# Gated cross-attention, then top-two expert feed-forward with layer normalization

A Trainium2 kernel in raw Bass, and a series of changes to it. Each change is traced through the code, then its result is given.

The first phase runs 32 pairs of batches through normalization, attention, a tanh gate and a router, and stores one record per token in DRAM. A middle step ranks tokens by their ordered pair of experts and places them in 120 tiles of 128 tokens. The second phase treats the tiles as 60 units of two: Pool gathers records into an eight-slot `tok`, PE applies two expert layers with up-projection weights that ACT copies, DVE mixes and normalizes, and Pool scatters the rows. `skewed` staggers the stages on each engine by lags, with a static prologue, a hardware loop and a static tail. Counting semaphores order the engines, and also order an engine against its own earlier instructions.

## The inputs

The reference program's inputs, by name, type and shape:

~~~text
x: float32 [64, 128, 128]
ctx_1024: float32 [64, 77, 128]
L0_xattn_q_w: float32 [128, 128]
L0_xattn_k_w: float32 [128, 128]
L0_xattn_norm_w: float32 [128]
L0_xattn_gate_w: float32 [128, 128]
L0_xattn_gate_b: float32 [128]
L0_ffn_gate_W: float32 [128, 8]
L0_ffn_gate_b: float32 [8]
L0_ffn_W1: float32 [8, 128, 256]
L0_ffn_b1: float32 [8, 256]
L0_ffn_W2: float32 [8, 256, 128]
L0_ffn_b2: float32 [8, 128]
L0_ffn_ln_gamma: float32 [128]
L0_ffn_ln_beta: float32 [128]
~~~

## The kernel

This version passes the check below. Parts that the changes do not touch are left out, as marked.

~~~python
from contextlib import ExitStack
import concourse.bass as bass
from concourse import mybir
F32 = mybir.dt.float32
BF16 = mybir.dt.bfloat16
U32 = mybir.dt.uint32
I32 = mybir.dt.int32
ALU = mybir.AluOpType
ACT = mybir.ActivationFunctionType
AX_X = mybir.AxisListType.X
B, S, D = 64, 128, 128
SC = 77
E, H = 8, 256
HH = H // 128
G = 2
NP = B // G
CODES = E * E
TILES = 120
T = S + SC
REC = 2 * D + 2
BC = E * D // 128 + 1
EPS_LN, EPS_RMS = 1e-5, 1e-6
NEG = -1.0e30
UNROLL = 4
TG = 2
UNITS = TILES // TG
BG = 4
PD = 4
RING = 8
ROWS = 4
SKIPPED = 1.0e6
UP = H + HH
WE = UP + HH * D
def skewed(engine, count, unroll, lags, body):
    last = max(lags)
    first = -(-last // unroll) * unroll
    for i in range(first):
        body(i, i % unroll, [l for l in lags if i >= l])
    end = first + (count - first) // unroll * unroll
    with engine.Fori(first // unroll, end // unroll) as turn:
        for k in range(unroll):
            body(turn * unroll + k, k, lags)
    for i in range(end, count + last):
        body(i, i % unroll, [l for l in lags if 0 <= i - l < count])
def free(engine, semaphore, per, unit, depth):
    if isinstance(unit, int) and unit < depth:
        return
    engine.wait_ge(semaphore, (unit - (depth - 1)) * per)
def program(nc, x, ctx, q_w, k_w, norm_w, gate_w, gate_b, router_w, router_b, W1, b1, W2, b2,
            gamma, beta, out):
    stack = ExitStack()
    with stack:
        def sb(name, shape, dt=F32):
            return stack.enter_context(nc.sbuf_tensor(name, shape, dt))
        def sem(name):
            return stack.enter_context(nc.semaphore(name))
        out_rows = out.rearrange("b s d -> (b s) d")
        records = nc.dram_tensor("records", [B * S, REC], F32).ap()
# ... lines 59 to 155 left out
        scatter_at = sb("scatter_at", [128, TILES], U32)
        gather_now = sb("gather_now", [128, RING * TG], U32)
        scatter_now = sb("scatter_now", [128, RING * TG], U32)
        tok = sb("tok", [128, RING, TG, REC])
        w_up1 = sb("w_up1", [128, 2, TG, UP])
        w_up2 = sb("w_up2", [128, 2, TG, UP])
        h1t = sb("h1t", [128, 2, TG, 128])
        hid1 = sb("hid1", [128, 2, TG, HH, 128])
        boost = sb("boost", [128, 2, TG, D])
        mixed = sb("mixed", [128, 2, TG, D])
        boostt = sb("boostt", [128, 2, TG, 128])
        hid2 = sb("hid2", [128, 2, TG, HH, 128])
        z = sb("z", [128, 2, TG, D])
        statsz = sb("statsz", [128, 2, TG, 6])
        mvz = sb("mvz", [128, 2, TG, 2])
        varz = sb("varz", [128, 2, TG])
        scalez = sb("scalez", [128, 2, TG])
        y = sb("y", [128, TG, D])
        row_out = sb("row_out", [128, ROWS, TG, D])
        def bank(name):
            return stack.enter_context(nc.psum_tensor(name, [128, 512], F32))
        bT, bC, bL, bP, bZ, bO, bH, bR = [bank(f"bank{n}") for n in range(8)]
        s_w, s_bias, s_norm_w, s_qkg = sem("weights_in"), sem("biases_in"), sem("norm_weight_in"), sem("qkg_in")
        lg_ready, weight1_ready = sem("lg_ready"), sem("weight1_ready")
        s_we = sem("experts_in")
        s_c = sem("constants")
        s_setup_pe = sem("setup_pe")
        s_setup_act = sem("setup_act")
        x_ready = [sem(f"x_ready{k}") for k in range(4)]
        stored = [sem(f"record_stored{k}") for k in range(4)]
        stats_ready, mv_ready, var_ready = sem("stats_ready"), sem("mv_ready"), sem("var_ready")
        scales_ready, shift_ready, xh_ready = sem("scales_ready"), sem("shift_ready"), sem("xh_ready")
        tokens_normed, vw_ready, tokens_transposed = sem("tokens_normed"), sem("vw_ready"), sem("tokens_transposed")
        tT_ready, scoremix_done, gate_done = sem("tT_ready"), sem("scoremix_done"), sem("gate_done")
        cA_ready, tanh_ready, scores_done = sem("cA_ready"), sem("tanh_ready"), sem("scores_done")
        max_ready, prob_ready, prob_transposed = sem("max_ready"), sem("prob_ready"), sem("prob_transposed")
# ... lines 192 to 229 left out
        SETUP_LOADS = 2 * G + 2
        parts = nc.dram_tensor("bias_parts", [3, 128 * BC], BF16).ap()
        BIAS = ((0, E * D // 128), (E * D // 128, 1))
        @block.sync
        def _(sp):
            def load(i, k):
                if not (isinstance(i, int) and i < 4):
                    sp.wait_ge(xh_ready, i - 3)
                    sp.wait_ge(attended, i - 3)
                sp.dma_start(x_in[:, k, :, :], x_v[i]).then_inc(x_ready[k], 16)
                sp.dma_start(c_in[:, k, :, :], c_v[i]).then_inc(x_ready[k], 16)
# ... lines 241 to 257 left out
            for (at, n), dst in zip(BIAS, (b2s[:, :, :].rearrange("t e d -> t (e d)"), gbs[:, :])):
                sp.dma_start(dst, parts[:, 128 * at:128 * (at + n)]).then_inc(s_bin, 16)
            def body(i, k, live):
                if 0 in live and not (isinstance(i, int) and i < 2):
                    load(i, k)
                if isinstance(i, int) and i == 4:
                    for e in range(E):
# ... lines 265 to 267 left out
                        sp.dma_start(We[:, e, H:UP], b1[e].rearrange("(s p) -> p s", p=128),
                                     allow_slow_non_contiguous=True).then_inc(s_we, 16)
                if 7 in live:
                    q, r = i - 7, (k - 7) % 4
# ... lines 272 to 279 left out
        def _(pool):
# ... lines 281 to 304 left out
            def body(i, k, live):
# ... lines 306 to 311 left out
                if 0 in live:
                    q, b = i, k % 2
                    pool.wait_ge(var_ready, q + 1)
                    pool.tensor_tensor(scale[:, b].rearrange("p a g -> p (a g)"),
                                       var_ab[:, b].rearrange("p a g -> p (a g)"),
                                       minus_half[:, :], ALU.pow).then_inc(scales_ready, 1)
                if 3 in live:
                    q, r, b = i - 3, (k - 3) % 4, (k - 3) % 2
                    pool.wait_ge(gated_ready, q + 1)
                    pool.tensor_tensor(x1[:, b, :, :], gated[:, b, :, :], xh[:, r, :, :], ALU.add).then_inc(x1_ready, 1)
                    if isinstance(q, int) and q == 0:
                        pool.wait_ge(s_w, 16 * SETUP_LOADS)
                    pool.wait_ge(x1_ready, q + 1)
                    if not (isinstance(q, int) and q < 4):
                        pool.wait_ge(stored[r], (q - r) * 4)
                    pool.tensor_tensor(rec[:, r, :, D:2 * D], x1[:, b, :, :], beta_bc[:, :, :], ALU.add).then_inc(x1b_ready, 1)
                    pool.wait_ge(var1_ready, q + 1)
                    pool.tensor_tensor(scale1[:, b, :], var1[:, b, :], minus_half[:, 0:G], ALU.pow).then_inc(scale1_ready, 1)
            skewed(pool, NP, UNROLL, [0, 1, 3], body)
            pool.wait_ge(B_idx, 1)
            for r in range(4):
                pool.wait_ge(stored[r], 16 * (NP // 4))
            def unit(i, k, live):
                if 6 in live:
                    u, b = i - 6, k % 2
                    pool.wait_ge(varz_ready, u + 1)
                    pool.tensor_tensor(scalez[:, b, :], varz[:, b, :], minus_half[:, 0:TG], ALU.pow).then_inc(scalez_ready, 1)
                if 7 in live:
                    u, b = i - 7, (k - 7) % ROWS
                    pool.wait_ge(rows_ready, u + 1)
                    pool.nop(nofuse=True)
                    for g in range(TG):
                        n = (k - 7) % RING * TG + g
                        pool.indirect_dma_start(out_rows, bass.IndirectOffsetOnAxis(ap=scatter_now[:, n:n + 1], axis=0),
                                                row_out[:, b, g, :], None, bounds_check=B * S - 1, oob_is_err=False
                                                ).then_inc(scattered[b * TG + g], 16)
                if 1 in live:
                    u, r = i - 1, (k - 1) % RING
                    pool.wait_ge(gather_cols, u + 1)
                    free(pool, rows_ready, 1, u, RING)
                    pool.nop(nofuse=True)
                    for g in range(TG):
                        n = r * TG + g
                        pool.indirect_dma_start(tok[:, r, g, :], None, records,
                                                bass.IndirectOffsetOnAxis(ap=gather_now[:, n:n + 1], axis=0)
                                                ).then_inc(gathered[n], 16)
            skewed(pool, UNITS, RING, [1, 6, 7], unit)
            for n in range(ROWS * TG):
                pool.wait_ge(scattered[n], 16 * (UNITS // ROWS))
        @block.tensor
        def _(pe):
            pe.wait_ge(s_c, 2)
            pe.matmul(bR[:, 0:G * CODES], ones_h[:, :], zeros_h[:, :], start=True, stop=False, skip_group_check=True)
            pe.wait_ge(s_qkg, 48)
            pe.matmul(bL[:, 0:128], qw[:, :], kw[:, :], start=True, stop=True)
            pe.transpose(bL[:, 128:256], gw[:, :], ident[:, :]).then_inc(s_setup_pe, 1)
            def body(i, k, live):
                first = isinstance(i, int)
                if 1 in live:
                    q, r = i - 1, (k - 1) % 4
                    pe.wait_ge(x_ready[r], (q - r) * 8 + 32)
                    for g in range(G):
                        pe.transpose(bC[:, g * SC:(g + 1) * SC], c_in[:, r, g, :], ident[0:SC, 0:SC])
                    pe.wait_ge(tokens_normed, q + 1)
                    for g in range(G):
                        pe.transpose(bT[:, (G + g) * S:(G + g + 1) * S], h0_half[:, r, g, :], ident[:, :])
                    pe.wait_ge(vw_ready, q + 1)
                    for g in range(G):
                        mm = pe.transpose(bT[:, g * S:(g + 1) * S], vw[:, r, g, :], ident[:, :])
                    mm.then_inc(tokens_transposed, 1)
                if 4 in live:
                    q, r = i - 4, k % 4
                    pe.wait_ge(h1_ready, q + 1)
                    for g in range(G):
                        mm = pe.transpose(bH[:, g * S:(g + 1) * S], rec[:, r, g, 0:D], ident[:, :])
                    mm.then_inc(h1_transposed, 1)
                if 2 in live:
                    q, b = i - 2, k % 2
                    if first and q == 0:
                        pe.wait_ge(s_bin, 32)
                    for g in range(G):
                        pe.matmul(bZ[:, g * D:(g + 1) * D], tT[:, b, 1, g, :], gwT[:, :], start=True, stop=False)
                        mm = pe.matmul(bZ[:, g * D:(g + 1) * D], ones_h[0:3, :], gbs[:, :], start=False, stop=True)
                    mm.then_inc(gate_done, 1)
                if 1 in live:
                    q, b = i - 1, (k - 1) % 2
                    if first and q == 0:
                        pe.wait_ge(s_setup_act, 1)
                    pe.wait_ge(tT_ready, q + 1)
                    pe.matmul(bC[:, G * SC:G * SC + G * S], score_m[:, :],
                              tT[:, b, 0, :, :].rearrange("p g s -> p (g s)"), start=True, stop=True).then_inc(scoremix_done, 1)
                if 2 in live:
                    q, b = i - 2, k % 2
                    pe.wait_ge(prob_ready, q + 1)
                    for g in range(G):
                        pe.transpose(bP[:, g * S:(g + 1) * S], prob[:, b, g, 0:S], ident[:, :])
                        mm = pe.transpose(bP[0:SC, (G + g) * S:(G + g + 1) * S], prob[:, b, g, S:T], ident[:, :])
                    mm.then_inc(prob_transposed, 1)
                if 1 in live:
                    q, b = i - 1, (k - 1) % 2
                    pe.wait_ge(cA_ready, q + 1)
                    for g in range(G):
                        A = cA[:, b, G * SC + g * S:G * SC + (g + 1) * S]
                        o = g * 256
                        pe.matmul(bL[:, o:o + S], A, tT[:, b, 0, g, :], start=True, stop=False)
                        pe.matmul(bL[:, o:o + S], ident_h[:, :], mask_h[:, :], start=False, stop=True)
                        mm = pe.matmul(bL[:, o + S:o + T], A, cA[:, b, g * SC:(g + 1) * SC], start=True, stop=True)
                    mm.then_inc(scores_done, 1)
                if 2 in live:
                    q, r, b = i - 2, (k - 2) % 4, k % 2
                    free(pe, diff_ready, 1, q, 1)
                    pe.wait_ge(pT_ready, q + 1)
                    for g in range(G):
                        pe.matmul(bO[:, g * D:(g + 1) * D], pTs[:, b, g, :], vw[:, r, g, :], start=True, stop=False)
                        mm = pe.matmul(bO[:, g * D:(g + 1) * D], pTc[:, b, g, :], c_in[:, r, g, :], start=False, stop=True)
                    mm.then_inc(attended, 1)
                if 6 in live:
                    q = i - 6
# ... lines 430 to 433 left out
                    pe.matmul(bR[:, 0:CODES], ones_h[:, :], pair_hot[:, CODES:2 * CODES], start=False, stop=False,
                              skip_group_check=True).then_inc(rank_base_done, 1)
                if 5 in live:
                    q = i - 5
# ... lines 438 to 441 left out
                    pe.matmul(bR[:, CODES:2 * CODES], ones_h[:, :], pair_hot[:, 0:CODES], start=False, stop=False,
                              skip_group_check=True).then_inc(rank_done, 1)
                if 4 in live:
                    q, b = i - 4, k % 2
                    pe.wait_ge(h1T_ready, q + 1)
                    for g in range(G):
                        mm = pe.matmul(bO[:, G * D + g * E:G * D + (g + 1) * E], h1T[:, b, g, :], rw[:, :],
                                       start=True, stop=True)
                    mm.then_inc(router_done, 1)
            skewed(pe, NP, UNROLL, [1, 2, 4, 5, 6], body)
            pe.wait_ge(diff_ready, NP)
            def group(i, k):
                pe.wait_ge(B_place, i + 1)
                pe.wait_ge(B_place_act, i + 1)
                for n in range(BG):
                    first, last = (isinstance(i, int) and i == at and n == at * (BG - 1) // (B // BG - 1)
                                   for at in (0, B // BG - 1))
                    mm = pe.matmul(bO[:, 0:TILES], is_place[:, k, n, :], is_tile[:, k, n, :], start=first, stop=last,
                                   skip_group_check=True)
                mm.then_inc(B_free, 1)
            for i in range(PD):
                group(i, i)
# ... lines 464 to 468 left out
            pe.wait_ge(B_col, 1)
            pe.matmul(bP[0:1, 0:128], tile_code[:, :], ident[:, :], start=True, stop=True).then_inc(B_row, 1)
            pe.wait_ge(s_we, 16 * 3 * E)
            pe.wait_ge(B_rowdone, 1)
            registers = [pe.alloc_register(f"pe_expert{n}") for n in range(2 * TG)]
            def up(dst, w, xt):
                for s in range(HH):
                    mm = pe.matmul(dst[:, s * 128:(s + 1) * 128], w[:, s * 128:(s + 1) * 128], xt, start=True, stop=True)
                return mm
            def down(dst, hT, e):
                for s in range(HH):
                    pe.matmul(dst, hT[:, s, :], We[:, bass.ds(e, 1), UP + s * D:UP + (s + 1) * D], start=s == 0, stop=False)
                return pe.matmul(dst, ones_h[0:3, :], b2s[:, bass.ds(e, 1), :], start=False, stop=True)
            def unit(i, k, live):
                pe.load(registers, plan[0:1, bass.ds(i, 1), 2:4, :].rearrange("p u n g -> p (u n g)"))
                e = [pe.snap(r, min_val=0, max_val=E - 1) for r in registers]
                if 3 in live:
                    u, r = i - 3, (k - 3) % RING
                    for g in range(TG):
                        pe.wait_ge(gathered[r * TG + g], (u - r) * (16 // RING) + 16)
                        mm = pe.transpose(bT[:, g * 128:(g + 1) * 128], tok[:, r, g, 0:D], ident[:, :])
                    mm.then_inc(records_transposed, 1)
                if 4 in live:
                    u, b = i - 4, (k - 4) % 2
                    free(pe, mixed_ready, 1, u, 1)
                    pe.wait_ge(hid1_ready, u + 1)
                    for g in range(TG):
                        mm = down(bP[:, g * D:(g + 1) * D], hid1[:, b, g], e[g])
                    mm.then_inc(out1_done, 1)
                if 3 in live:
                    u, b = i - 3, (k - 3) % 2
                    pe.wait_ge(recordsT_ready, u + 1)
                    for g in range(TG):
                        mm = up(bC[:, g * H:(g + 1) * H], w_up1[:, b, g, :], h1t[:, b, g, :])
                    mm.then_inc(up1_done, 1)
                if 4 in live:
                    u, b = i - 4, (k - 4) % 2
                    pe.wait_ge(boost_ready, u + 1)
                    for g in range(TG):
                        mm = pe.transpose(bZ[:, g * 128:(g + 1) * 128], boost[:, b, g, :], ident[:, :])
                    mm.then_inc(boostT_done, 1)
                if 5 in live:
                    u, b = i - 5, (k - 5) % 2
                    free(pe, z_ready, TG, u, 1)
                    pe.wait_ge(hid2_ready, u + 1)
                    for g in range(TG):
                        mm = down(bR[:, g * D:(g + 1) * D], hid2[:, b, g], e[TG + g])
                    mm.then_inc(out2_done, 1)
                if 4 in live:
                    u, b = i - 4, (k - 4) % 2
                    pe.wait_ge(boostT_ready, u + 1)
                    for g in range(TG):
                        mm = up(bO[:, g * H:(g + 1) * H], w_up2[:, b, g, :], boostt[:, b, g, :])
                    mm.then_inc(up2_done, 1)
            skewed(pe, UNITS, RING, [3, 4, 5], unit)
        @block.scalar
        def _(act):
            for dst, src in ((qw, q_w), (kw, k_w), (gw, gate_w)):
                act.dma_start(dst[:, :], src).then_inc(s_qkg, 16)
            def body(i, k, live):
                if isinstance(i, int) and i == 1:
                    act.wait_ge(s_setup_pe, 1)
                    act.activation(score_m[:, :], bL[:, 0:128], ACT.Copy, scale=D ** -0.5)
                    act.activation(gwT[:, :], bL[:, 128:256], ACT.Copy).then_inc(s_setup_act, 1)
                if 4 in live:
                    q, r, b = i - 4, k % 4, k % 2
# ... lines 535 to 539 left out
                if 1 in live:
                    q, b = i - 1, (k - 1) % 2
                    act.wait_ge(tokens_transposed, q + 1)
                    act.activation(tT[:, b].rearrange("p a g s -> p (a g s)"), bT[:, :], ACT.Copy).then_inc(tT_ready, 1)
                if 2 in live:
                    q, b = i - 2, k % 2
# ... lines 546 to 558 left out
                if 2 in live:
                    q, r = i - 2, (k - 2) % 4
                    act.wait_ge(gate_done, q + 1)
                    act.activation(tanh_z[:, r].rearrange("p g d -> p (g d)"), bZ[:, 0:G * D], ACT.Tanh).then_inc(tanh_ready, 1)
                if 2 in live:
                    q, b = i - 2, k % 2
# ... lines 565 to 583 left out
            def group(i, k):
                free(act, B_free, 1, i, PD)
                for n in range(BG - 1):
                    a = act.activation(distance[:, k, n, :], codes_f[:, :], ACT.Square, scale=-1.0,
                                       bias=place[:, bass.ds(i * BG + n, 1)])
                a.then_inc(B_distance, 1)
                act.wait_ge(B_distance, i + 1)
                act.activation(is_place[:, k, 0:BG - 1, :].rearrange("p n c -> p (n c)"),
                               distance[:, k].rearrange("p n c -> p (n c)"), ACT.Relu, scale=-1.0,
                               bias=ones_f[:, 0:1]).then_inc(B_place_act, 1)
# ... lines 594 to 601 left out
            def weights(dst, e):
                return act.activation(dst, We[:, bass.ds(e, 1), 0:UP], ACT.Copy)
            def unit(i, k, live):
                act.load(registers, plan[0:1, bass.ds(i + 1, 1), 0:2, :].rearrange("p u n g -> p (u n g)"))
                e = [act.snap(r, min_val=0, max_val=E - 1) for r in registers]
                if 3 in live:
                    u, b = i - 3, (k - 3) % 2
                    act.wait_ge(records_transposed, u + 1)
                    act.activation(h1t[:, b].rearrange("p g t -> p (g t)"), bT[:, 0:TG * 128], ACT.Copy).then_inc(recordsT_ready, 1)
                if 2 in live:
                    b = k % 2
                    free(act, hid1_ready, 1, i - 2, 2)
                    for g in range(TG):
                        weights(w_up1[:, b, g, :], e[g])
                if 3 in live:
                    u, b = i - 3, (k - 3) % 2
                    act.wait_ge(up1_done, u + 1)
                    for g in range(TG):
                        for n in range(HH):
                            at = (g * HH + n) * 128
                            a = act.activation(hid1[:, b, g, n, :], bC[:, at:at + 128], ACT.Relu,
                                               bias=w_up1[:, b, g, H + n:H + n + 1])
                    a.then_inc(hid1_ready, 1)
                if 4 in live:
                    u, b = i - 4, (k - 4) % 2
                    act.wait_ge(boostT_done, u + 1)
                    act.activation(boostt[:, b].rearrange("p g t -> p (g t)"), bZ[:, 0:TG * 128], ACT.Copy).then_inc(boostT_ready, 1)
                if 3 in live:
                    b = (k - 3) % 2
                    free(act, hid2_ready, 1, i - 3, 2)
                    for g in range(TG):
                        weights(w_up2[:, b, g, :], e[TG + g])
            skewed(act, UNITS, RING, [2, 3, 4], unit)
        @block.vector
        def _(dve):
            def body(i, k, live):
                if 2 in live:
                    q, b = i - 2, k % 2
                    dve.wait_ge(scores_done, q + 1)
                    dve.tensor_reduce(negmax[:, b, :], bL[:, :].rearrange("p (g t) -> p g t", g=G)[:, :, 0:T],
                                      AX_X, ALU.max, negate=True).then_inc(max_ready, 1)
                if 0 in live:
                    q, r = i, k
                    dve.wait_ge(x_ready[r], (q - r) * 8 + 32)
                    for g in range(G):
# ... lines 647 to 653 left out
                if 1 in live:
                    q, r = i - 1, (k - 1) % 4
                    dve.wait_ge(tokens_normed, q + 1)
                    dve.scalar_tensor_tensor(xh[:, r, :, :], h0_half[:, r, :, :], 2.0, x_in[:, r, :, :],
                                             ALU.mult, ALU.add).then_inc(xh_ready, 1)
                if 5 in live:
                    q = i - 5
                    dve.wait_ge(router_done, q + 1)
                    dve.tensor_tensor(lg[:, :, :], bO[:, G * D:G * D + G * E].rearrange("p (g e) -> p g e", g=G),
                                      rb_bc[:, :, :], ALU.add).then_inc(lg_ready, 1)
                if 0 in live:
                    dve.wait_ge(stats_ready, i + 1)
# ... lines 666 to 682 left out
                if 0 in live:
                    q, b = i, k % 2
                    dve.wait_ge(mv_ready, q + 1)
                    dve.tensor_scalar(var_ab[:, b, 0, :], mv[:, b, :, 1], 1.0 + EPS_RMS, EPS_RMS * EPS_LN,
                                      ALU.mult, ALU.add)
                    dve.tensor_scalar(var_ab[:, b, 1, :], mv[:, b, :, 1], EPS_LN, 4.0, ALU.add, ALU.mult).then_inc(var_ready, 1)
                if 3 in live:
                    q, r, b = i - 3, (k - 3) % 4, (k - 3) % 2
# ... lines 691 to 696 left out
                if 6 in live:
                    q, b = i - 6, k % 2
                    dve.wait_ge(hotR_ready, q + 1)
                    dve.tensor_reduce(rank[:, bass.ts(q, G)], hotR[:, :, :], AX_X, ALU.add).then_inc(rank_ready, 1)
                    dve.wait_ge(lexp_ready, q + 1)
                    dve.tensor_reduce(lsum[:, :], lexp[:, b, :, :], AX_X, ALU.add).then_inc(lsum_ready, 1)
                if 3 in live:
                    q, r, b = i - 3, (k - 3) % 4, (k - 3) % 2
                    dve.wait_ge(tanh_ready, q + 1)
                    dve.wait_ge(diff_ready, q + 1)
                    dve.scalar_tensor_tensor(gated[:, b, :, :], tanh_z[:, r, :, :], 1.0, diff[:, :, :],
                                             ALU.add, ALU.mult).then_inc(gated_ready, 1)
                if 5 in live:
                    q, b = i - 5, (k - 5) % 2
# ... lines 711 to 737 left out
                if 5 in live:
                    q = i - 5
                    dve.wait_ge(topi_ready, q + 1)
                    dve.scalar_tensor_tensor(code[:, bass.ts(q, G)], topi[:, :, 0], float(E), topi[:, :, 1],
                                             ALU.mult, ALU.add).then_inc(code_ready, 1)
                if 5 in live:
                    q = i - 5
# ... lines 745 to 748 left out
                if 3 in live:
# ... lines 750 to 759 left out
                    dve.wait_ge(mv1_ready, q + 1)
                    dve.tensor_scalar(var1[:, b, :], mv1[:, b, :, 1], EPS_LN, None, ALU.add).then_inc(var1_ready, 1)
                if isinstance(i, int) and i == 0:
                    split_biases()
            def split_biases():
                dve.wait_ge(s_bias, 32)
                dve.tensor_scalar(bias_col[:, BC - 1:BC], bias_col[:, BC - 1:BC], 0.5, None, ALU.mult).then_inc(vs, 1)
                dve.wait_ge(vs, 1)
                dve.tensor_copy(part0[:, 0, :], bias_col[:, :]).then_inc(vs, 1)
# ... lines 769 to 786 left out
            dve.tensor_scalar(rank_hi[:, :], rank_i[:, :], 7, None, ALU.logical_shift_right)
            dve.tensor_scalar(tiles_i[:, :], count_i[:, :], 7, None, ALU.logical_shift_right).then_inc(tiles_ready, 1)
            dve.wait_ge(tiles_ready, 1)
            dve.tensor_copy(place[:, :], rank_lo[:, :]).then_inc(B_rank, 1)
            dve.tensor_copy(tiles_f[:, :], tiles_i[:, :]).then_inc(tiles_f_ready, 1)
            dve.wait_ge(tiles_f_ready, 1)
            dve.tensor_tensor_scan(tile_end[:, :], ones_f[:, :], tiles_f[:, :], 0.0, ALU.mult, ALU.add).then_inc(tile_end_ready, 1)
            dve.wait_ge(tile_end_ready, 1)
            dve.tensor_tensor(start_h[:, :], tile_end[:, :], tiles_f[:, :], ALU.subtract).then_inc(starts_ready, 1)
            dve.tensor_scalar(ended[:, :], tile_end[:, :], part_f[:, 0:1], None, ALU.is_le).then_inc(ended_ready, 1)
            dve.wait_ge(starts_ready, 1)
            dve.tensor_tensor(hot_start[:, :, :], hot[:, :, :],
                              start_h[:, :].unsqueeze(1).to_broadcast([128, 64, CODES]), ALU.mult).then_inc(hot_start_ready, 1)
            dve.wait_ge(ended_ready, 1)
            dve.tensor_reduce(tile_code[:, :], ended[:, :], AX_X, ALU.add).then_inc(tile_code_ready, 1)
            half = CODES
            source = hot_start
            step = 0
            for target in (half1, half2, half3):
                half //= 2
                step += 1
                dve.wait_ge(hot_start_ready, step)
                dve.tensor_tensor(target[:, :, :], source[:, :, 0:half], source[:, :, half:2 * half], ALU.add).then_inc(hot_start_ready, 1)
                source = target
            dve.wait_ge(tile_code_ready, 1)
            dve.tensor_scalar(tile_code[:, :], tile_code[:, :], float(CODES - 1), None, ALU.min).then_inc(B_col, 1)
            dve.wait_ge(hot_start_ready, step + 1)
            dve.tensor_reduce(start_of[:, :], source[:, :, :], AX_X, ALU.add).then_inc(start_of_ready, 1)
            dve.wait_ge(start_of_ready, 1)
            dve.tensor_tensor(tile_of[:, :], start_of[:, :], rank_hi[:, :], ALU.add).then_inc(tile_of_ready, 1)
            dve.wait_ge(tile_of_ready, 1)
            def group(i, k):
                free(dve, B_free, 1, i, PD)
                n = BG - 1
                dve.tensor_scalar(is_place[:, k, n, :], codes_f[:, :], place[:, bass.ds(i * BG + n, 1)], None, ALU.is_equal)
                for n in range(BG):
                    v = dve.tensor_scalar(is_tile[:, k, n, :], codes_f[:, 0:TILES], tile_of[:, bass.ds(i * BG + n, 1)],
                                          token_f[:, bass.ds(i * BG + n, 1)], ALU.is_equal, ALU.mult)
                v.then_inc(B_place, 1)
# ... lines 826 to 834 left out
            dve.wait_ge(slots_ready, 1)
            dve.scalar_tensor_tensor(scatter_at[:, :], slots[:, :], -1.0, empty[:, :], ALU.add, ALU.add).then_inc(B_idx, 1)
            dve.wait_ge(B_row, 1)
            dve.tensor_copy(tile_row[:, :], bP[0:1, 0:128]).then_inc(tile_row_ready, 1)
# ... lines 839 to 845 left out
            def unit(i, k, live):
                if 0 in live:
                    u, r = i, k
                    if k % 2 == 0:
                        free(dve, records_transposed, 1, u, RING - 1)
                        dve.tensor_copy(gather_now[:, r * TG:(r + 2) * TG],
                                        gather_at[:, bass.ds(u * TG, 2 * TG)]).then_inc(gather_cols, 2)
                if 4 in live:
                    u, r, b = i - 4, (k - 4) % RING, (k - 4) % 2
                    dve.wait_ge(out1_done, u + 1)
                    dve.scalar_tensor_tensor(boost[:, b], bP[:, 0:TG * D].rearrange("p (g d) -> p g d", g=TG), 0.5,
                                             tok[:, r, :, 0:D], ALU.mult, ALU.add).then_inc(boost_ready, 1)
                    for g in range(TG):
                        v = dve.scalar_tensor_tensor(mixed[:, b, g, :], bP[:, g * D:(g + 1) * D], tok[:, r, g, 2 * D:2 * D + 1],
                                                     tok[:, r, g, 0:D], ALU.mult, ALU.add)
                    v.then_inc(mixed_ready, 1)
                if 6 in live:
                    u, r, b, o = i - 6, (k - 6) % RING, k % 2, (k - 6) % ROWS
                    if r % 2 == 0:
                        dve.tensor_copy(scatter_now[:, r * TG:(r + 2) * TG],
                                        scatter_at[:, bass.ds(u * TG, 2 * TG)]).then_inc(scatter_cols, 1)
                    dve.wait_ge(scalez_ready, u + 1)
                    for g in range(TG):
                        v = dve.scalar_tensor_tensor(y[:, g, :], z[:, b, g, :], mvz[:, b, g, 0:1], gamma_bc[:, :],
                                                     ALU.subtract, ALU.mult)
                    v.then_inc(y_ready, 1)
                    dve.wait_ge(y_ready, u + 1)
                    for g in range(TG):
                        if not (isinstance(u, int) and u < ROWS):
                            dve.wait_ge(scattered[o * TG + g], (u - o) * (16 // ROWS))
                        v = dve.scalar_tensor_tensor(row_out[:, o, g, :], y[:, g, :], scalez[:, b, g:g + 1], tok[:, r, g, D:2 * D],
                                                     ALU.mult, ALU.add)
                    v.then_inc(rows_ready, 1)
                if 5 in live:
                    u, r, b = i - 5, (k - 5) % RING, (k - 5) % 2
                    dve.wait_ge(out2_done, u + 1)
                    for g in range(TG):
                        dve.scalar_tensor_tensor(z[:, b, g, :], bR[:, g * D:(g + 1) * D], tok[:, r, g, 2 * D + 1:2 * D + 2],
                                                 mixed[:, b, g, :], ALU.mult, ALU.add).then_inc(z_ready, 1)
                    for g in range(TG):
                        dve.wait_ge(z_ready, TG * u + g + 1)
                        dve.bn_stats(statsz[:, b, g, :], z[:, b, g, :]).then_inc(zstats_ready, 1)
                    dve.wait_ge(zstats_ready, TG * (u + 1))
                    dve.nop(nofuse=True)
                    for g in range(TG):
                        v = dve.bn_aggr(mvz[:, b, g, :], statsz[:, b, g, :])
                    v.then_inc(zmv_ready, 1)
                    dve.wait_ge(zmv_ready, u + 1)
                    dve.tensor_scalar(varz[:, b, :], mvz[:, b, :, 1], EPS_LN, None, ALU.add).then_inc(varz_ready, 1)
                if 4 in live:
                    u, b = i - 4, (k - 4) % 2
                    dve.wait_ge(up2_done, u + 1)
                    for g in range(TG):
                        for n in range(HH):
                            at = (g * HH + n) * 128
                            v = dve.tensor_scalar(hid2[:, b, g, n, :], bO[:, at:at + 128], w_up2[:, b, g, H + n:H + n + 1],
                                                  0.0, ALU.add, ALU.max)
                    v.then_inc(hid2_ready, 1)
            skewed(dve, UNITS, RING, [0, 4, 5, 6], unit)
            dve.wait_ge(scatter_cols, UNITS // 2)
_INS = ["x", "ctx_1024", "L0_xattn_q_w", "L0_xattn_k_w", "L0_xattn_norm_w", "L0_xattn_gate_w", "L0_xattn_gate_b",
        "L0_ffn_gate_W", "L0_ffn_gate_b", "L0_ffn_W1", "L0_ffn_b1", "L0_ffn_W2", "L0_ffn_b2", "L0_ffn_ln_gamma",
        "L0_ffn_ln_beta"]
_OUTS = [((B, S, D), "float32")]
def kernel(**inputs):
    import numpy as np
    import concourse.bacc as bacc
    from concourse.bass_utils import run_bass_kernel_spmd
    nc = bacc.Bacc("TRN2", target_bir_lowering=False, num_devices=1)
    arrays, args = {}, []
    for name in _INS:
        a = np.ascontiguousarray(inputs[name])
        arrays[f"in_{name}_dram"] = a
        args.append(nc.dram_tensor(f"in_{name}_dram", a.shape, mybir.dt.from_np(a.dtype), kind="ExternalInput").ap())
    for n, (shape, dtype) in enumerate(_OUTS):
        args.append(nc.dram_tensor(f"out_{n}_dram", shape, mybir.dt.from_np(np.dtype(dtype)), kind="ExternalOutput").ap())
# ... lines 922 to 925 left out
~~~

## The check

Each version is built for the chip and then run in the instruction-level simulator with its race detector on. The run must end, and the outputs must be finite and agree with the reference within bounds. A version can fail by a data race (a PSUM bank conflict among them), a semaphore race, a deadlock, NaN or inf, wrong values, a read of memory that it has not written, or a refusal by the build. The simulator fills memory that was never written with NaN and refuses most reads of bytes that still belong to an earlier tile.

## Change 1, to the kernel above

~~~diff
--- before.py
+++ after.py
@@ -168,8 +168,8 @@
         z = sb("z", [128, 2, TG, D])
         statsz = sb("statsz", [128, 2, TG, 6])
         mvz = sb("mvz", [128, 2, TG, 2])
-        varz = sb("varz", [128, 2, TG])
-        scalez = sb("scalez", [128, 2, TG])
+        varz = sb("varz", [128, 4, TG])
+        scalez = sb("scalez", [128, 4, TG])
         y = sb("y", [128, TG, D])
         row_out = sb("row_out", [128, ROWS, TG, D])
         def bank(name):
@@ -332,16 +332,18 @@
             for r in range(4):
                 pool.wait_ge(stored[r], 16 * (NP // 4))
             def unit(i, k, live):
-                if 6 in live:
-                    u, b = i - 6, k % 2
-                    pool.wait_ge(varz_ready, u + 1)
-                    pool.tensor_tensor(scalez[:, b, :], varz[:, b, :], minus_half[:, 0:TG], ALU.pow).then_inc(scalez_ready, 1)
-                if 7 in live:
-                    u, b = i - 7, (k - 7) % ROWS
+                if 7 in live and (k - 7) % 2 == 0:
+                    u, c = i - 7, (k - 7) % 4
+                    pool.wait_ge(varz_ready, u + 2)
+                    pool.tensor_tensor(scalez[:, c:c + 2, :].rearrange("p u g -> p (u g)"),
+                                       varz[:, c:c + 2, :].rearrange("p u g -> p (u g)"),
+                                       minus_half[:, 0:2 * TG], ALU.pow).then_inc(scalez_ready, 2)
+                if 8 in live:
+                    u, b = i - 8, (k - 8) % ROWS
                     pool.wait_ge(rows_ready, u + 1)
                     pool.nop(nofuse=True)
                     for g in range(TG):
-                        n = (k - 7) % RING * TG + g
+                        n = (k - 8) % RING * TG + g
                         pool.indirect_dma_start(out_rows, bass.IndirectOffsetOnAxis(ap=scatter_now[:, n:n + 1], axis=0),
                                                 row_out[:, b, g, :], None, bounds_check=B * S - 1, oob_is_err=False
                                                 ).then_inc(scattered[b * TG + g], 16)
@@ -355,7 +357,7 @@
                         pool.indirect_dma_start(tok[:, r, g, :], None, records,
                                                 bass.IndirectOffsetOnAxis(ap=gather_now[:, n:n + 1], axis=0)
                                                 ).then_inc(gathered[n], 16)
-            skewed(pool, UNITS, RING, [1, 6, 7], unit)
+            skewed(pool, UNITS, RING, [1, 7, 8], unit)
             for n in range(ROWS * TG):
                 pool.wait_ge(scattered[n], 16 * (UNITS // ROWS))
         @block.tensor
@@ -859,8 +861,8 @@
                         v = dve.scalar_tensor_tensor(mixed[:, b, g, :], bP[:, g * D:(g + 1) * D], tok[:, r, g, 2 * D:2 * D + 1],
                                                      tok[:, r, g, 0:D], ALU.mult, ALU.add)
                     v.then_inc(mixed_ready, 1)
-                if 6 in live:
-                    u, r, b, o = i - 6, (k - 6) % RING, k % 2, (k - 6) % ROWS
+                if 7 in live:
+                    u, r, b, o = i - 7, (k - 7) % RING, (k - 7) % 2, (k - 7) % ROWS
                     if r % 2 == 0:
                         dve.tensor_copy(scatter_now[:, r * TG:(r + 2) * TG],
                                         scatter_at[:, bass.ds(u * TG, 2 * TG)]).then_inc(scatter_cols, 1)
@@ -873,7 +875,7 @@
                     for g in range(TG):
                         if not (isinstance(u, int) and u < ROWS):
                             dve.wait_ge(scattered[o * TG + g], (u - o) * (16 // ROWS))
-                        v = dve.scalar_tensor_tensor(row_out[:, o, g, :], y[:, g, :], scalez[:, b, g:g + 1], tok[:, r, g, D:2 * D],
+                        v = dve.scalar_tensor_tensor(row_out[:, o, g, :], y[:, g, :], scalez[:, o, g:g + 1], tok[:, r, g, D:2 * D],
                                                      ALU.mult, ALU.add)
                     v.then_inc(rows_ready, 1)
                 if 5 in live:
@@ -891,7 +893,7 @@
                         v = dve.bn_aggr(mvz[:, b, g, :], statsz[:, b, g, :])
                     v.then_inc(zmv_ready, 1)
                     dve.wait_ge(zmv_ready, u + 1)
-                    dve.tensor_scalar(varz[:, b, :], mvz[:, b, :, 1], EPS_LN, None, ALU.add).then_inc(varz_ready, 1)
+                    dve.tensor_scalar(varz[:, (k - 5) % 4, :], mvz[:, b, :, 1], EPS_LN, None, ALU.add).then_inc(varz_ready, 1)
                 if 4 in live:
                     u, b = i - 4, (k - 4) % 2
                     dve.wait_ge(up2_done, u + 1)
@@ -901,7 +903,7 @@
                             v = dve.tensor_scalar(hid2[:, b, g, n, :], bO[:, at:at + 128], w_up2[:, b, g, H + n:H + n + 1],
                                                   0.0, ALU.add, ALU.max)
                     v.then_inc(hid2_ready, 1)
-            skewed(dve, UNITS, RING, [0, 4, 5, 6], unit)
+            skewed(dve, UNITS, RING, [0, 4, 5, 7], unit)
             dve.wait_ge(scatter_cols, UNITS // 2)
 _INS = ["x", "ctx_1024", "L0_xattn_q_w", "L0_xattn_k_w", "L0_xattn_norm_w", "L0_xattn_gate_w", "L0_xattn_gate_b",
         "L0_ffn_gate_W", "L0_ffn_gate_b", "L0_ffn_W1", "L0_ffn_b1", "L0_ffn_W2", "L0_ffn_b2", "L0_ffn_ln_gamma",
~~~

The Pool's inverse square root now runs once per pair of units over four-slot `varz` and `scalez`, and DVE's normalize step and Pool's scatter each move one turn later. Two things are to be checked: whether each write of the single buffer `y` is ordered after the previous unit's reads, including in the last turns, and whether the `varz` and `scalez` slots agree on both engines.

DVE's lag-7 block writes `y` and then reads it for `row_out`. The lag-5 block follows, and its `dve.wait_ge(z_ready, TG * u + g + 1)` awaits DVE instructions issued behind those reads. The Trainium skill's PSUM page calls the VectorE queue strict FIFO, so while lag 5 is live the next turn's `y` write is ordered.

Lag 5 ends with unit 59 in turn 64. Turn 65 normalizes unit 58, turn 66 unit 59. Turn 66 writes `y` behind `dve.wait_ge(scalez_ready, u + 1)`, a wait for 60. Pool's `pow` for units 58 and 59 adds 2 once `varz_ready` is 60, a count DVE reached in turn 64. Turn 65's `y_ready` wait covers only the `y` writes. So unit 59's write is not synchronized with unit 58's reads: a data race on `y`.

`(k - 5) % 4`, `c` and `o` all follow the unit modulo 4, so the `varz` and `scalez` slots agree.

Verdict: it fails with a data race.

Result: the version failed with a data race.

~~~text
RaceCondition: Single-core race (core 0)
WRITE(y) without proper synchronization with prior op READ(y) which is DVE instruction #2274, but this WRITE is only synchronized with DVE instructions through #2273.
Prior Instruction I-7499 : DVE TensorScalarPtr wait:S[scattered4]>=224 out=[dt.float32@row_out_set+512:[[1024, 128], [1, 128]]] in=[dt.float32@y_set:[[256, 128], [1, 128]], dt.float32@scalez_set+4:[[8, 128], [1, 1]], dt.float32@tok_set+1160:[[4128, 128], [1, 128]]] op0=AluOpType.mult reverse0=False op1=AluOpType.add reverse1=False apply_transpose=False is_tensor_scalar_addr=False is_scalar_tensor_tensor=True is_tensor_tensor_scan=False negate_second_output=False 
[cut]
~~~

## Change 2, to the kernel above

~~~diff
--- before.py
+++ after.py
@@ -168,8 +168,8 @@
         z = sb("z", [128, 2, TG, D])
         statsz = sb("statsz", [128, 2, TG, 6])
         mvz = sb("mvz", [128, 2, TG, 2])
-        varz = sb("varz", [128, 2, TG])
-        scalez = sb("scalez", [128, 2, TG])
+        varz = sb("varz", [128, 4, TG])
+        scalez = sb("scalez", [128, 4, TG])
         y = sb("y", [128, TG, D])
         row_out = sb("row_out", [128, ROWS, TG, D])
         def bank(name):
@@ -332,16 +332,18 @@
             for r in range(4):
                 pool.wait_ge(stored[r], 16 * (NP // 4))
             def unit(i, k, live):
-                if 6 in live:
-                    u, b = i - 6, k % 2
-                    pool.wait_ge(varz_ready, u + 1)
-                    pool.tensor_tensor(scalez[:, b, :], varz[:, b, :], minus_half[:, 0:TG], ALU.pow).then_inc(scalez_ready, 1)
-                if 7 in live:
-                    u, b = i - 7, (k - 7) % ROWS
+                if 7 in live and (k - 7) % 2 == 0:
+                    u, c = i - 7, (k - 7) % 4
+                    pool.wait_ge(varz_ready, u + 2)
+                    pool.tensor_tensor(scalez[:, c:c + 2, :].rearrange("p u g -> p (u g)"),
+                                       varz[:, c:c + 2, :].rearrange("p u g -> p (u g)"),
+                                       minus_half[:, 0:2 * TG], ALU.pow).then_inc(scalez_ready, 2)
+                if 8 in live:
+                    u, b = i - 8, (k - 8) % ROWS
                     pool.wait_ge(rows_ready, u + 1)
                     pool.nop(nofuse=True)
                     for g in range(TG):
-                        n = (k - 7) % RING * TG + g
+                        n = (k - 8) % RING * TG + g
                         pool.indirect_dma_start(out_rows, bass.IndirectOffsetOnAxis(ap=scatter_now[:, n:n + 1], axis=0),
                                                 row_out[:, b, g, :], None, bounds_check=B * S - 1, oob_is_err=False
                                                 ).then_inc(scattered[b * TG + g], 16)
@@ -355,7 +357,7 @@
                         pool.indirect_dma_start(tok[:, r, g, :], None, records,
                                                 bass.IndirectOffsetOnAxis(ap=gather_now[:, n:n + 1], axis=0)
                                                 ).then_inc(gathered[n], 16)
-            skewed(pool, UNITS, RING, [1, 6, 7], unit)
+            skewed(pool, UNITS, RING, [1, 7, 8], unit)
             for n in range(ROWS * TG):
                 pool.wait_ge(scattered[n], 16 * (UNITS // ROWS))
         @block.tensor
@@ -859,11 +861,13 @@
                         v = dve.scalar_tensor_tensor(mixed[:, b, g, :], bP[:, g * D:(g + 1) * D], tok[:, r, g, 2 * D:2 * D + 1],
                                                      tok[:, r, g, 0:D], ALU.mult, ALU.add)
                     v.then_inc(mixed_ready, 1)
-                if 6 in live:
-                    u, r, b, o = i - 6, (k - 6) % RING, k % 2, (k - 6) % ROWS
+                if 7 in live:
+                    u, r, b, o = i - 7, (k - 7) % RING, (k - 7) % 2, (k - 7) % ROWS
                     if r % 2 == 0:
                         dve.tensor_copy(scatter_now[:, r * TG:(r + 2) * TG],
                                         scatter_at[:, bass.ds(u * TG, 2 * TG)]).then_inc(scatter_cols, 1)
+                    if 5 not in live:
+                        free(dve, rows_ready, 1, u, 1)
                     dve.wait_ge(scalez_ready, u + 1)
                     for g in range(TG):
                         v = dve.scalar_tensor_tensor(y[:, g, :], z[:, b, g, :], mvz[:, b, g, 0:1], gamma_bc[:, :],
@@ -873,7 +877,7 @@
                     for g in range(TG):
                         if not (isinstance(u, int) and u < ROWS):
                             dve.wait_ge(scattered[o * TG + g], (u - o) * (16 // ROWS))
-                        v = dve.scalar_tensor_tensor(row_out[:, o, g, :], y[:, g, :], scalez[:, b, g:g + 1], tok[:, r, g, D:2 * D],
+                        v = dve.scalar_tensor_tensor(row_out[:, o, g, :], y[:, g, :], scalez[:, o, g:g + 1], tok[:, r, g, D:2 * D],
                                                      ALU.mult, ALU.add)
                     v.then_inc(rows_ready, 1)
                 if 5 in live:
@@ -891,7 +895,7 @@
                         v = dve.bn_aggr(mvz[:, b, g, :], statsz[:, b, g, :])
                     v.then_inc(zmv_ready, 1)
                     dve.wait_ge(zmv_ready, u + 1)
-                    dve.tensor_scalar(varz[:, b, :], mvz[:, b, :, 1], EPS_LN, None, ALU.add).then_inc(varz_ready, 1)
+                    dve.tensor_scalar(varz[:, (k - 5) % 4, :], mvz[:, b, :, 1], EPS_LN, None, ALU.add).then_inc(varz_ready, 1)
                 if 4 in live:
                     u, b = i - 4, (k - 4) % 2
                     dve.wait_ge(up2_done, u + 1)
@@ -901,7 +905,7 @@
                             v = dve.tensor_scalar(hid2[:, b, g, n, :], bO[:, at:at + 128], w_up2[:, b, g, H + n:H + n + 1],
                                                   0.0, ALU.add, ALU.max)
                     v.then_inc(hid2_ready, 1)
-            skewed(dve, UNITS, RING, [0, 4, 5, 6], unit)
+            skewed(dve, UNITS, RING, [0, 4, 5, 7], unit)
             dve.wait_ge(scatter_cols, UNITS // 2)
 _INS = ["x", "ctx_1024", "L0_xattn_q_w", "L0_xattn_k_w", "L0_xattn_norm_w", "L0_xattn_gate_w", "L0_xattn_gate_b",
         "L0_ffn_gate_W", "L0_ffn_gate_b", "L0_ffn_W1", "L0_ffn_b1", "L0_ffn_W2", "L0_ffn_b2", "L0_ffn_ln_gamma",
~~~

Pool's `pow` covers two units per call with four-slot `varz` and `scalez`, the normalize and scatter steps run one turn later, and DVE gains a `rows_ready` wait when lag 5 is not live. Two things are to be checked: whether `y` is rewritten only after its last reads in every turn, and whether Pool's wait for `varz_ready` at `u + 2` can always be met.

Each DVE lag-7 block writes `y`, waits for `y_ready`, and reads `y` for `row_out`; the last read adds 1 to `rows_ready`. The lag-5 block's `dve.wait_ge(z_ready, TG * u + g + 1)` then awaits instructions behind those reads in a queue that the Trainium skill's PSUM page calls strict FIFO. Lag 5 is live through turn 64. Turns 65 and 66 run `free(dve, rows_ready, 1, u, 1)`, waiting for 58 and 59, the counts left by units 57 and 58. Every `y` write follows the previous reads.

Pool's `pow` for even u stands in its turn u + 7 and needs `varz_ready` at u + 2, which DVE reaches in turn u + 6. That turn needs `scalez_ready` at u, from Pool's turn u + 5, and the scatter of unit u - 5, from turn u + 3. PE's turn u + 6 awaits the gather of unit u + 3, from Pool's turn u + 4. All lie earlier, and the last pair needs 60 of 60.

DVE rewrites a `varz` slot in turn u + 9, after its `scalez_ready` wait in turn u + 7.

Verdict: it passes the check.

Result: the version passed the check.

## Change 3, on top of change 2

~~~diff
--- before.py
+++ after.py
@@ -895,7 +895,7 @@
                         v = dve.bn_aggr(mvz[:, b, g, :], statsz[:, b, g, :])
                     v.then_inc(zmv_ready, 1)
                     dve.wait_ge(zmv_ready, u + 1)
-                    dve.tensor_scalar(varz[:, (k - 5) % 4, :], mvz[:, b, :, 1], EPS_LN, None, ALU.add).then_inc(varz_ready, 1)
+                    dve.tensor_scalar(varz[:, b, :], mvz[:, b, :, 1], EPS_LN, None, ALU.add).then_inc(varz_ready, 1)
                 if 4 in live:
                     u, b = i - 4, (k - 4) % 2
                     dve.wait_ge(up2_done, u + 1)
@@ -905,7 +905,7 @@
                             v = dve.tensor_scalar(hid2[:, b, g, n, :], bO[:, at:at + 128], w_up2[:, b, g, H + n:H + n + 1],
                                                   0.0, ALU.add, ALU.max)
                     v.then_inc(hid2_ready, 1)
-            skewed(dve, UNITS, RING, [0, 4, 5, 7], unit)
+            skewed(dve, UNITS, RING, [0, 4, 5, 6], unit)
             dve.wait_ge(scatter_cols, UNITS // 2)
 _INS = ["x", "ctx_1024", "L0_xattn_q_w", "L0_xattn_k_w", "L0_xattn_norm_w", "L0_xattn_gate_w", "L0_xattn_gate_b",
         "L0_ffn_gate_W", "L0_ffn_gate_b", "L0_ffn_W1", "L0_ffn_b1", "L0_ffn_W2", "L0_ffn_b2", "L0_ffn_ln_gamma",
~~~

DVE's write of `varz` returns to the slot index `b`, and the lag list that DVE passes to `skewed` becomes `[0, 4, 5, 6]`. Two things are to be checked: whether every `varz` slot that Pool's `pow` reads holds the variance of its unit, and whether each lag that DVE's `unit` tests for is in that list, so that `rows_ready` and `scatter_cols` reach their awaited counts.

DVE's lag-5 block writes `varz[:, b, :]` with `b` equal to `(k - 5) % 2`: units 0 and 1 take slots 0 and 1, and unit 2 takes slot 0 again. Pool's first `pow`, in its turn 7, reads slots 0 and 1 once `varz_ready` is 2. DVE's wait for `scalez_ready` stands under `if 7 in live`, and `[0, 4, 5, 6]` holds no 7, so that wait never runs.

DVE writes unit 2's variance in its turn 7, after `out2_done` reaches 3. PE's turn 7 comes to that point behind the gathers of unit 4, which Pool issues in turn 5, ahead of the `pow`. So the overwrite of slot 0 is not ordered after Pool's read: a data race on `varz`.

The missing lag also keeps `rows_ready` at 0 and `scatter_cols` at 0 of 30, so Pool would stop in turn 8. The `pow` over the unwritten slots 2 and 3 stands in turn 9, behind that stop. DVE's third `varz` write depends on neither, so the race is met first.

Verdict: it fails with a data race.

Result: the version failed with a data race.

~~~text
RaceCondition: Single-core race (core 0)
WRITE(varz) without proper synchronization with prior op READ(varz) which is Pool instruction #197, but this WRITE is only synchronized with Pool instructions through #184.
Prior Instruction I-463 :  PL TensorTensor out=[dt.float32@scalez_set:[[8, 128], [1, 4]]] in=[dt.float32@varz_set:[[8, 128], [1, 4]], dt.float32@minus_half_set:[[4, 128], [1, 4]]] op=AluOpType.pow  update:S[scalez_ready]+=2
Current Instruction I-6834 : DVE TensorScalarPtr wait:S[zmv_ready]>=3 out=[dt.float32@varz_set:[[8, 128], [1, 2]]] in=[dt.float32@mvz_set+1:[[8, 128], [2, 2]], 0.00001] op0=AluOpType.add reverse0=False op1=AluOpType.bypass reverse1=False apply_transpose=False is_tensor_scalar_addr=False is_scalar_tensor_tensor=False is_tensor_tensor_scan=False negate_second_output=False  update:S[varz_ready]++1
~~~

## Change 4, to the kernel above

~~~diff
--- before.py
+++ after.py
@@ -628,7 +628,6 @@
                     act.activation(boostt[:, b].rearrange("p g t -> p (g t)"), bZ[:, 0:TG * 128], ACT.Copy).then_inc(boostT_ready, 1)
                 if 3 in live:
                     b = (k - 3) % 2
-                    free(act, hid2_ready, 1, i - 3, 2)
                     for g in range(TG):
                         weights(w_up2[:, b, g, :], e[TG + g])
             skewed(act, UNITS, RING, [2, 3, 4], unit)
~~~

The ACT engine no longer waits on `hid2_ready` before it copies the next expert weights into `w_up2`. Two things are to be checked: whether ACT's remaining waits order each `w_up2` overwrite after DVE's bias reads for `hid2` two units earlier, and whether they also order it after PE's `up` matmuls on that slot, in the first and last turns of `skewed` too.

ACT copies into `w_up2` for unit u in its turn u + 3, just after the lag-4 block's `act.wait_ge(boostT_done, u + 1)`, which there concerns unit u - 1. PE raises that count after its wait for `boost_ready` at u. DVE produces that `boost` in its turn u + 3, behind the `hid2` instructions of unit u - 2, which end its turn u + 2. VectorE's queue is strict FIFO, so the chain `boost_ready`, `boostT_done` puts the bias reads of the same slot before ACT's overwrite.

PE's `up` matmuls into `bO` for unit u - 2 end its turn u + 2, ahead of the `boost` transposes in turn u + 3. The Trainium skill's TensorE page says matmuls complete in program order, so `boostT_done` covers them. DVE's wait for `up2_done` before `hid2` covers them as well.

ACT's turns 3 and 4 fill slots 0 and 1 for the first time, so nothing has read them. From turn 5 to turn 62, where unit 59 is copied, lag 4 is live whenever lag 3 is, so the ordering wait is always present.

Verdict: it passes the check.

Result: the version passed the check.
